# A change to a kernel

A Trainium2 kernel in raw Bass. Each change is traced through the code before it is run; then its result is given, and at the end why.

## The inputs

From the reference program:

~~~python
kernel_name = 'mk_gnn_preln_d4_gnn_r32_7fdc14'
~~~

The reference program's inputs, by name, type and shape:

~~~text
x: float32 [3125, 128]
src: int32 [53125]
dst: int32 [53125]
edge_type_8: int32 [53125]
edge_weight: float32 [53125]
L0_gnn_W1: float32 [128, 128]
L0_gnn_W2: float32 [128, 128]
L0_gnn_a_s: float32 [128]
L0_gnn_a_t: float32 [128]
L1_gnn_weight: float32 [4, 128, 128]
L1_gnn_w_comp: float32 [8, 4]
L1_gnn_root_weight: float32 [128, 128]
L1_gnn_bias: float32 [128]
L2_gnn_W1: float32 [128, 128]
L2_gnn_b1: float32 [128]
L2_gnn_g1: float32 [128]
L2_gnn_be1: float32 [128]
L2_gnn_W2: float32 [128, 128]
L2_gnn_b2: float32 [128]
L2_gnn_g2: float32 [128]
L2_gnn_be2: float32 [128]
L3_gnn_Wq1: float32 [128, 128]
L3_gnn_bq1: float32 [128]
L3_gnn_Wk1: float32 [128, 128]
L3_gnn_bk1: float32 [128]
L3_gnn_Wv1: float32 [128, 128]
L3_gnn_bv1: float32 [128]
L3_gnn_We1: float32 [1, 128]
L3_gnn_Ws1: float32 [128, 128]
L3_gnn_bs1: float32 [128]
L3_gnn_Wq2: float32 [128, 128]
L3_gnn_bq2: float32 [128]
L3_gnn_Wk2: float32 [128, 128]
L3_gnn_bk2: float32 [128]
L3_gnn_Wv2: float32 [128, 128]
L3_gnn_bv2: float32 [128]
L3_gnn_We2: float32 [1, 128]
L3_gnn_Ws2: float32 [128, 128]
L3_gnn_bs2: float32 [128]
~~~

## The kernel

This version passes the check below. Parts that the changes do not touch are left out, as marked.

~~~python
import concourse.bass as bass
from concourse import mybir
from contextlib import ExitStack
class Tally:
    def __init__(self, sem):
        self.sem, self.n, self.at = sem, 0, None
    def enter(self, i, per):
        self.at = (i, per, self.n)
    def leave(self, trips):
        _, per, start = self.at
        self.n, self.at = start + per * trips, None
    def leave_iteration(self):
        assert self.n - self.at[2] == self.at[1], (self.n - self.at[2], self.at[1])
# ... lines 14 to 17 left out
    def value(self):
        return self.n if self.at is None else self.at[0] * self.at[1] + self.n
def gnn_stack_kernel(nc, A, out):
# ... lines 21 to 23 left out
    N, D = A["x"].shape
    E = A["src"].shape[0]
    P = 128
    TPG, GPC = 4, 8
# ... lines 28 to 32 left out
    NP = NB * P
    NBK = -(-N // P)
    NV = NBK * P
# ... lines 36 to 40 left out
    RSLOTS = [24, 15, 15]
    FIRST_SLOT = [16, 0, 0]
    LAG = 12
    SBN = 3
# ... lines 45 to 47 left out
    NREL, NBASE = A["L1_gnn_w_comp"].shape
# ... lines 49 to 57 left out
    NSLOT = 5
    assert NP % NCH == 0 and NCH * TPC * P - E < P and TPC * HEADS == P
    ctx = ExitStack()
    with ctx:
# ... lines 62 to 72 left out
        rel_d = dram("relation_rows", (NV * NREL, D))
        gcn_d = dram("gcn_rows", (NV, D))
        kv_d = dram("key_value_rows", (NV, 2 * D))
        q0_d = dram("gat_target_scores", (NP, 4))
        q_d = dram("query_rows", (NP, 132))
# ... lines 78 to 137 left out
        Wr = sb("relation_weights", [P, NREL, D])
# ... lines 139 to 143 left out
        Rq = [sb(f"query_key_value_weights_{i}", [P, 388]) for i in range(2)]
        bq = [sb(f"query_key_value_bias_{i}", [P, 388]) for i in range(2)]
# ... lines 146 to 157 left out
        wcomp = sb("relation_coefficients", [P, NREL * NBASE])
        at_dinv = LRING * TPG * D
        at_stage = at_dinv + NP
        at_part = at_stage + 4096
        assert at_part + NV <= RSLOTS[1] * TPG * 2 * D and RSLOTS[0] * TPG * 132 <= RSLOTS[1] * TPG * 2 * D
        lrows = ring[:, 0:at_dinv].rearrange("p (t w) -> p t w", w=D)
        dinvT = ring[:, at_dinv:at_stage]
        stage = ring[:, at_stage:at_part]
# ... lines 166 to 191 left out
        QX = [ctx.enter_context(nc.psum_tensor(f"QX{i}", [P, TPG, 256], f32)) for i in range(2)]
# ... lines 193 to 196 left out
        QXf = [q[:].rearrange("p t w -> p (t w)") for q in QX]
        names = """query_pads_stored tstored0 tstored1 tstored2 tstored3 tstored4 staged_odd part_ready ext_zeroed edge_ready
# ... lines 199 to 205 left out
            delta_ready fac_psum ident_ready wprep_done we_ready r0_ready tab_kept rescaled gsum_done lin_used p_ready fac_ready msg_ready s_ready nu_ready nu_used factors_ready
            zeroed stats_ready sqrt_done norm_ready h_row hT_psum hT_block tab_psum staged stored0 stored1
            gcn_pre_psum gcn_pre_used
            blk_copied fin_psum fin_used ext_psum  deg_psum deg_sqrt
            gsum_psum gsum_ready gsq_ready gsqrt_done gcn_done    out_stored0  xo_ready
            numT_ready  hT_all deg_ready""".split()
        S = {n: sem(n) for n in names}
        gathered = [sem(f"gathered{g}") for g in range(max(RSLOTS))]
        lgathered = [sem(f"linear_gathered{g}") for g in range(LRING)]
        qwin_in = [sem(f"qwin_in{g}") for g in range(QS)]
# ... lines 216 to 227 stand in the diff
                slot = gi % slots
                of.update({b: gi for b in range(b0, b0 + m)})
                groups.append((slot, b0, m, count[slot]))
                count[slot] += 16 * PARTS[n]
                b0 += m
            assert b0 == NBK
# ... lines 234 to 245 stand in the diff
               dict(k=1, H=HEADS, table=kv_d, width=2 * D, win=q_d, ww=132, v0=D),
               dict(k=2, H=HEADS, table=kv_d, width=2 * D, win=q_d, ww=132, v0=D)]
        LIN = [dict(k=0, table=rel_d, idx=relI), dict(k=1, table=gcn_d, idx=srcI), dict(k=2, table=gcn_d, idx=srcI)]
        ORDER = ["att0", "lin0", "lin1", "lin2", "att1", "att2"]
        att_base = lambda a: a["k"] * NG
        last_step = NG + LAG + 2
        def in_slot(s, ring_size):
            return s // ring_size + 1
        def landed(k, s):
            slot = s % RSLOTS[k]
            before = sum(-(-(NG - slot) // RSLOTS[j]) for j in range(k) if slot < RSLOTS[j])
            return 16 * TPG * (before + in_slot(s, RSLOTS[k]))
        def rows_of(a, s):
            rows = ring[:, 0:RSLOTS[a["k"]] * TPG * a["width"]].rearrange("p (t w) -> p t w", w=a["width"])
            at = TPG * ((s + FIRST_SLOT[a["k"]]) % RSLOTS[a["k"]])
            return rows[:, at:at + TPG, :]
# ... lines 262 to 266 left out
        def load_values(engine, at, name, n, top):
            held = [engine.alloc_register(f"{name}_{t}") for t in range(n)]
            engine.load(held, at)
            return [engine.snap(r, donate=True, min_val=0, max_val=top) for r in held]
        @block.sync
        def _(sp):
# ... lines 273 to 281 left out
            for name, to in (("src", src_in.bitcast(i32)), ("edge_type_8", type_in.bitcast(i32)), ("edge_weight", ew_in)):
                sp.dma_start(to[:, 0:NCH - 1, :], A[name][0:full].rearrange("(c t p) -> t c p", t=TPC, p=P)
                             ).then_inc(S["edges_loaded"], 16)
                sp.dma_start(to[0:rows, NCH - 1, :], A[name][full:full + rows * P].rearrange("(t p) -> t p", p=P)
                             ).then_inc(S["edges_loaded"], 16)
                sp.dma_start(to[rows:rows + 1, NCH - 1, 0:E - full - rows * P],
# ... lines 288 to 292 left out
                for h in range(HEADS):
                    sp.dma_start(dst3[j].bitcast(i32)[TPC * h:TPC * h + TPC], v).then_inc(S["dst_loaded"], 16)
            bv = dpad[1:EP + 1].rearrange("(c t p) -> t c p", t=TPC, p=P)
            sp.dma_start(base_col.bitcast(i32), bv[:, :, 0]).then_inc(S["dst_loaded"], 16)
            sp.dma_start(baseI[:], dpad[1:EP + 1].rearrange("(g q) -> g q", q=P)[:, 0].unsqueeze(0)).then_inc(S["dst_loaded"], 16)
            sp.dma_start(nbI[:], dpad[0:EP].rearrange("(c q) -> c q", q=TPC * P)[:, 0].unsqueeze(0)).then_inc(S["dst_loaded"], 16)
            def store_tables(n, parts):
                for slot, b0, m, _ in STORE[n]:
                    if n == 3:
                        sp.wait_ge(S["staged"], STG[3] + (b0 + m + 1) // 2)
# ... lines 303 to 309 stand in the diff
                                     rows[:, :, off:off + width]).then_inc(S[f"tstored{slot}"], 16)
            def tables_stored(n):
                for slot in range(NSLOT):
                    sp.wait_ge(S[f"tstored{slot}"], TOTAL[n][slot])
            def attention_inputs(a):
                b, k = att_base(a), a["k"]
                row = 4 * a["ww"]
                win = a["win"].rearrange("n w -> (n w)").bitcast(u8)
                sp.wait_ge(S["offsets_ready"], 1 if k == 0 else 2)
                sp.wait_ge(S["spans_ready"], 1)
                def row_inputs(s):
                    half = s // 2 % 2
                    if s >= 4:
                        sp.wait_ge(S["st_ready"], b + s - 2)
                    sp.dma_start(drow_sb[:, half, :], drow[s * TPG * P:(s + 2) * TPG * P].unsqueeze(0).broadcast_to([P, 2 * TPG * P])
                                 ).then_inc(S[f"drow_in{half}"], 16)
                row_inputs(0)
                row_inputs(2)
                for s in range(NG):
                    if s % 2 == 0 and s + 4 < NG:
                        row_inputs(s + 4)
                    bases = load_values(sp, baseI[0:1, TPG * s:TPG * s + TPG], f"base_{k}_{s}", TPG, 4 * a["ww"] * N)
                    if s >= QS:
                        sp.wait_ge(S["expand_done"], b + s - QS + 1)
                    for t in range(TPG):
                        sp.dma_start(qwin[:, s % QS, t, 0:a["ww"]].bitcast(u8),
                                     win[ds(bases[t], P * row)].rearrange("(p w) -> p w", w=row)).then_inc(qwin_in[s % QS], 16)
            store_tables(0, [(att0_d, 132, 0), (q0_d, 4, 129)])
# ... lines 338 to 341 left out
            sp.dma_start(penrow_d[1].rearrange("c t -> t c"), prefB[0:TPC, :, 0]).then_inc(S["pen_stored"], 16)
            sp.wait_ge(S["pen_stored"], 16)
            sp.wait_ge(S["stored1"], 16)
            for h in range(HEADS):
                sp.dma_start(penF_row[:, :, h, 1:TPC + 1], penrow_d[0:1]).then_inc(S["pen_loaded"], 16)
                sp.dma_start(penB_in[:, :, h, 0:TPC - 1], penrow_d[1:2, :, 0:TPC - 1]).then_inc(S["pen_loaded"], 16)
            sp.wait_ge(S["stored0"], 16)
            tables_stored(0)
            sp.wait_ge(S["query_pads_stored"], 32)
            attention_inputs(ATT[0])
# ... lines 352 to 361 stand in the diff
            sp.wait_ge(S["xo_ready"], NBK)
            sp.dma_start(out[FULLB * P:N, :], xN[0:LASTROWS, FULLB, :]).then_inc(S["out_stored0"], 16)
            sp.wait_ge(S["out_stored0"], 16 * 6)
        @block.gpsimd
        def _(pool):
            own = Tally(S["pool_own"])
            pool.memset(xN[:, FULLB:NB, :], 0.0).then_inc(S["x_zeroed"], 1)
            pool.memset(pads_sb[0:1, 0:1], -1)
            pool.memset(pads_sb[0:1, 1:1 + P], N).then_inc(S["consts_ready"], 1)
            for to in (src_in.bitcast(i32), type_in.bitcast(i32), ew_in):
                last = pool.memset(to[:, NCH - 1, :], 0)
# ... lines 373 to 382 left out
            pool.memset(penB_in, -BIG)
            pool.memset(rin[:], -BIG)
            pool.memset(alphax[:], 0.0)
            pool.memset(after_row[:], -BIG)
            pool.memset(delta_ext0[:], 0.0)
            pool.memset(extS[:], 0.0).then_inc(S["consts_ready"], 1)
            def attention_gathers(n, a):
                for slot in range(NSLOT):
                    pool.wait_ge(S[f"tstored{slot}"], TOTAL[n][slot])
                slots = RSLOTS[a["k"]]
# ... lines 393 to 398 stand in the diff
                        pool.indirect_dma_start(
                            out=rows_of(a, s)[:, t, :], out_offset=None, in_=a["table"],
                            in_offset=bass.IndirectOffsetOnAxis(ap=srcI[:, TPG * s + t:TPG * s + t + 1].bitcast(u32), axis=0)
                        ).then_inc(gathered[s % slots], 16)
            def linear_gathers(n, p):
                for slot in range(NSLOT):
                    pool.wait_ge(S[f"tstored{slot}"], TOTAL[n][slot])
                for k in range(NG):
                    K = NG * p["k"] + k
                    if k >= LRING:
# ... lines 409 to 414 left out
            def edge_parts(j):
                pool.wait_ge(S["part_ready"], j + 1)
                for b0, b1 in ((0, 1), (1, 3), (3, 6), (6, 10), (10, 15), (15, 20), (20, NBK)):
                    m = b1 - b0
                    part = edge_part[:, b0:b1, :]
                    own.step(pool.tensor_tensor(
                        part.rearrange("p b (h d) -> p b h d", h=HEADS),
                        WeB[j][:].rearrange("p (h d) -> p h d", h=HEADS).unsqueeze(1).broadcast_to([P, m, HEADS, HD]),
                        exN2[:, b0:b1, 0:4].unsqueeze(3).broadcast_to([P, m, HEADS, HD]), ALU.mult))
                    pool.wait_ge(own.sem, own.value())
                    last = pool.tensor_tensor(part, part, brow[:, 1 + j, :].unsqueeze(1).broadcast_to([P, m, D]), ALU.add)
                    if j == 1:
                        own.step(last)
                        pool.wait_ge(own.sem, own.value())
                        last = pool.tensor_tensor(part, part, xN[:, b0:b1, :], ALU.add)
                    last.then_inc(S["edge_ready"], m)
            pool.wait_ge(S["idx_ready"], 1)
            attention_gathers(0, ATT[0])
            pool.wait_ge(S["fin_psum"], NBK)
            pool.memset(numS[:, 0:NV], 0.0).then_inc(S["zeroed"], 1)
            linear_gathers(1, LIN[0])
            pool.wait_ge(S["deg_psum"], 13)
            pool.memset(extS[:, 0:NV], 0.0).then_inc(S["ext_zeroed"], 1)
            linear_gathers(2, LIN[1])
# ... lines 439 to 451 stand in the diff
            own = Tally(S["act_own"])
            act.wait_ge(S["consts_ready"], 1)
            act.dma_start(dpad[0:1].unsqueeze(0), pads_sb[0:1, 0:1]).then_inc(S["pads_stored"], 16)
            act.dma_start(dpad[E + 1:EP + 2].unsqueeze(0), pads_sb[0:1, 1:EP + 2 - E]).then_inc(S["pads_stored"], 16)
            def load(dst, src):
                act.dma_start(dst, src).then_inc(S["weights_in1"], 16)
            load(W1nat, A["L0_gnn_W1"])
            load(W2nat, A["L0_gnn_W2"])
            load(acol[:, 0:1], A["L0_gnn_a_t"].unsqueeze(1))
            load(acol[:, 1:2], A["L0_gnn_a_s"].unsqueeze(1))
            load(g1nat, A["L2_gnn_W1"])
            load(g2nat, A["L2_gnn_W2"])
            for q in range(2):
                for m, x in enumerate("kvq"):
                    load(Rq[q][:, m * D:(m + 1) * D], A[f"L3_gnn_W{x}{q + 1}"])
                    load(bq[q][:, m * D:(m + 1) * D], A[f"L3_gnn_b{x}{q + 1}"].unsqueeze(0).broadcast_to([P, D]))
# ... lines 468 to 473 left out
            load(wcomp[:], A["L1_gnn_w_comp"].rearrange("r b -> (r b)").unsqueeze(0).broadcast_to([P, NREL * NBASE]))
# ... lines 475 to 481 left out
            act.dma_start(q_d[NV:NP, :], fill[0:NP - NV, 0:132]).then_inc(S["query_pads_stored"], 16)
            SC = HD ** -0.5
            act.wait_ge(S["wT_ready"], 1)
            act.copy(R0[:, 0:D], QXf[1][:, 0:D])
            act.copy(R0[:, D:D + 2], QXf[1][:, 3 * D:3 * D + 2]).then_inc(S["r0_ready"], 1)
            act.copy(G1T[:], QXf[1][:, D:2 * D])
            act.copy(G2T[:], QXf[1][:, 2 * D:3 * D])
            act.copy(wqT.rearrange("p a b -> p (a b)"), QXf[1][:, 512:768]).then_inc(S["wT_used"], 1)
            act.wait_ge(S["wmul_ready"], 1)
            for q in range(2):
                act.mul(Rq[q][:, 2 * D:3 * D], Rq[q][:, 2 * D:3 * D], SC)
                act.mul(Rq[q][:, 3 * D:3 * D + 4], QXf[0][:, 512 + 4 * q:516 + 4 * q], SC)
                act.mul(bq[q][:, 2 * D:3 * D], bq[q][:, 2 * D:3 * D], SC)
                act.mul(bq[q][:, 3 * D:3 * D + 4], QXf[0][:, 520 + 4 * q:524 + 4 * q], SC)
# ... lines 496 to 509 left out
            def stage_table(b, n):
                to, slot, before = staged_rows(n, b)
                act.wait_ge(S["tab_psum"], NBK * n + b + 1)
                act.wait_ge(S[f"tstored{slot}"], before)
                if n == 0:
                    act.copy(to[:, 0:132], QXf[b % 2][:, 0:132]).then_inc(S["tab_kept"], 1)
                elif n == 1:
                    act.copy(to, QXf[b % 2][:, 0:NREL * D]).then_inc(S["staged"], 1)
                else:
                    act.activation(to, QXf[b % 2][:, 0:D], ACT.Copy, scale=dinvN[:, b:b + 1]).then_inc(S["staged"], 1)
            def norm_tables(m, n):
                for i in range(STEPS):
                    for j in range(NBT):
                        if BATCH[j][1] == i + 1:
                            deviations(m, j)
                    if i - 1 in AT and n in (2, 4):
                        turned(AT[i - 1], m)
                    if i in AT:
                        normed(AT[i], m)
                    if i - 2 in AT and n in (0, 1, 2):
                        stage_table(AT[i - 2], n)
            def attention(a):
# ... lines 532 to 557 left out
                def edge_onehots(s):
                    to = Sb[:, s % SBN]
# ... lines 560 to 563 left out
                    for t in range(TPG):
                        last = act.activation(to[:, t, :], iota_j[:], ACT.Square,
# ... lines 566 to 568 left out
                    act.activation(to, to, ACT.Relu, bias=1.0, scale=-1.0).then_inc(S["s_ready"], 1)
# ... lines 570 to 581 left out
            norm_tables(0, 0)
            attention(ATT[0])
            act.wait_ge(S["deg_ready"], 1)
            act.activation(dinvN[:, 0:NBK], exN[:, 0:NBK, 2], ACT.Sqrt, bias=1.0).then_inc(S["deg_sqrt"], 1)
            norm_tables(1, 1)
            for j in range(13):
                act.wait_ge(S["deg_psum"], j + 1)
                act.activation(dinvT[:, j * 256:(j + 1) * 256], QXf[j % 2][:, 0:256], ACT.Sqrt, bias=1.0
                               ).then_inc(S["deg_sqrt"], 1)
            norm_tables(2, 2)
# ... lines 592 to 604 left out
            for q in range(NCHK):
                for b in range(CH[q][0] // P, CH[q][1] // P):
                    if b % 2 == 0:
                        stage_table(b, 3)
# ... lines 609 to 613 left out
            norm_tables(3, 4)
            attention(ATT[1])
            for b in range(NBK):
                turned(b, 4)
            attention(ATT[2])
        @block.vector
        def _(dve):
# ... lines 621 to 623 left out
            def tt(o, x, y, op):
                return dve.tensor_tensor(o, x, y, op)
# ... lines 626 to 642 left out
            for q in range(NBASE):
                for r in range(NREL):
# ... lines 645 to 647 left out
                    else:
                        last = dve.scalar_tensor_tensor(Wr[:, r, :], basisW[:, q, :], co, Wr[:, r, :], ALU.mult, ALU.add)
# ... lines 650 to 652 left out
            dve.scalar_tensor_tensor(relI[:, 0:T], srcI[:, 0:T], float(NREL), MTB[:, 0:T], ALU.mult, ALU.add)
            dve.tensor_copy(ewP[:], QXf[0][:, 0:T]).then_inc(S["idx_ready"], 1)
            dve.wait_ge(S["r0_ready"], 1)
            then(tt(R0[:, 130:131], R0[:, 128:129], R0[:, 129:130], ALU.add))
# ... lines 657 to 678 left out
                    dve.tensor_copy(hT[:, b * P:(b + 1) * P], HP[b % 2][:, 0:P]).then_inc(S["hT_block"], 1)
            def kept_rows(b):
                to, slot, before = staged_rows(0, b)
                dve.wait_ge(S["tab_kept"], b + 1)
                dve.tensor_copy(wx[:, b, :], QXf[b % 2][:, 0:D])
                tt(to[:, 132:133], to[:, 130:131], to[:, 131:132], ALU.max).then_inc(S["staged"], 1)
            def stage_table(b, n):
                to, slot, before = staged_rows(n, b)
                dve.wait_ge(S["tab_psum"], NBK * n + b + 1)
                dve.wait_ge(S[f"tstored{slot}"], before)
# ... lines 689 to 695 stand in the diff
                o = NU[b % 2][:, 0:P]
                if f == 0:
                    dve.scalar_tensor_tensor(tmpA[:, b % 2, :], wx[:, b, :], exN2[:, b, 1:2], o, ALU.mult, ALU.add
                                             ).then_inc(S["fin_used"], 1)
                    dve.wait_ge(S["fin_used"], b + 1)
                    then(dve.scalar_tensor_tensor(xb, tmpA[:, b % 2, :], exN2[:, b, 3:4], xb, ALU.mult, ALU.add))
                elif f == 1:
                    tt(tmpA[:, b % 2, :], o, brow[:, 0, :], ALU.add).then_inc(S["fin_used"], 1)
                    dve.wait_ge(S["fin_used"], NBK + b + 1)
                    then(dve.scalar_tensor_tensor(xb, tmpA[:, b % 2, :], 0.0, xb, ALU.max, ALU.add))
                else:
                    tt(xb, o, xb, ALU.add).then_inc(S["fin_used"], 1)
                    dve.wait_ge(S["fin_used"], 2 * NBK + b + 1)
            def norm_tables(f, m, n):
                for i in range(STEPS):
                    if i - 1 in AT and n in (0, 1):
                        turned(AT[i - 1], m, n)
                    if i < NBK:
                        if f is not None:
                            new_rows(i, f)
                        for j in range(NBT):
                            if BATCH[j][1] == i + 1:
                                batch_stats(j)
                        if i + 1 not in [e for s, e in BATCH]:
                            row_stats(i)
                    for j in range(NBT):
                        if BATCH[j][1] == i:
                            batch_factors(j, m)
                    if i - 2 in AT and n == 0:
                        kept_rows(AT[i - 2])
                    if i - 2 in AT and n == 4:
                        stage_table(AT[i - 2], n)
            def attention(a):
                k, b, cb, H = a["k"], att_base(a), a["k"] * NCH, a["H"]
                L3 = k > 0
                LN = P
# ... lines 732 to 738 stand in the diff
                then(dve.memset(rin[:], -BIG))
                held = {}
                def products(s):
                    dve.wait_ge(S["expand_done"], b + s + 1)
                    dve.wait_ge(gathered[s % RSLOTS[k]], landed(k, s))
                    tt(prod[:, s % 2, :].rearrange("p (t w) -> p t w", w=D), QX[s % 2][:, :, 0:D],
                       rows_of(a, s)[:, :, 0:D], ALU.mult).then_inc(S["k_used"], 1)
                def head_sums(s):
                    g = s % GPC
                    dve.wait_ge(S["k_used"], kb + s + 1)
                    d.step(dve.tensor_reduce(
                        alphax[:, :, TPG * g:TPG * g + TPG].rearrange("p h t -> p t h"),
                        prod[:, s % 2, :].rearrange("p (t h d) -> p t h d", t=TPG, h=HEADS), AX.X, ALU.add))
                def add_sums(s):
# ... lines 753 to 760 left out
                    tt(numS[:, w], numS[:, w], NU[s % 2][:], ALU.add).then_inc(S["nu_used"], 1)
                    dve.wait_ge(S["ex_ready"], b + s + 1)
                    tt(extS[0:ex, w], extS[0:ex, w], MTB[0:ex, 0:SPAN], ALU.add).then_inc(S["ex_used"], 1)
                def messages(s):
# ... lines 765 to 767 left out
                    if L3:
                        last = tt(msg[:, s % 2].rearrange("p t (h d) -> p t h d", h=H), v, f, ALU.mult)
# ... lines 770 to 774 left out
                def self_scores(c):
                    return QXf[c % 2][:, 0:4 * TPC].rearrange("p (t w) -> p t w", w=4)
                def scores(c):
                    if L3:
                        dve.wait_ge(S["qwe_kept"], kb + GPC * c + GPC)
                        then(tt(am[:], qwe[:, c % 2], ewP[:, c * TPC:(c + 1) * TPC].unsqueeze(1).broadcast_to([P, HEADS, TPC]), ALU.mult))
                        tt(alpha[:], am[:], alphax[:], ALU.add).then_inc(S["alpha_ready"], 1)
                    else:
# ... lines 783 to 786 left out
                        at = (GPC * c + FIRST_SLOT[k]) % RSLOTS[k] * TPG
                        rows = ring[:, 0:RSLOTS[k] * TPG * 132].rearrange("p (t w) -> p t w", w=132)
                        then(tt(qwe[:, 0, 0, :], rows[:, at:at + TPC, D], qx[:, :, 0], ALU.add))
                        then(dve.scalar_tensor_tensor(alpha[:, 0, :], qwe[:, 0, 0, :], 0.2, qwe[:, 0, 0, :], ALU.mult, ALU.max))
                        tt(alphax[:, 0, :], alpha[:, 0, :], qx[:, :, 3], ALU.max).then_inc(S["alpha_ready"], 1)
                def tile_scans(c):
                    dve.wait_ge(S["xT_ready"], cb + c + 1)
                    dve.tensor_tensor_scan(Fs[0:LN, :], fpen[:, c, :], MID[0:LN, 0:P], -BIG, ALU.add, ALU.max)
                    dve.tensor_tensor_scan(Bs[0:LN, ::-1], bpen[:, c, :], MID[0:LN, P - 1::-1], -BIG, ALU.add, ALU.max
                                           ).then_inc(S["scans_ready"], 1)
                def row_scans(c):
# ... lines 798 to 802 left out
                    then(dve.tensor_tensor_scan(flat(SF), penF, flat(rin), -BIG, ALU.add, ALU.max))
# ... lines 804 to 806 left out
                    then(dve.tensor_tensor_scan(sbk[:, ::-1], penB, MID[0:1, 2 * P + LN - 1:2 * P - 1:-1], -BIG,
                                                ALU.add, ALU.max))
                    dve.tensor_copy(byh(after_row)[:, :, 0:TPC - 1], byh(sbrow)[:, :, 1:TPC]).then_inc(S["rowscan_ready"], 1)
                def segment_maxima(c):
                    dve.wait_ge(S["cols_ready"], cb + c + 1)
                    dve.scalar_tensor_tensor(Ms[0:LN, :], prefF[:, c, :], MID[0:LN, 384:385], Fs[0:LN, :], ALU.add, ALU.max)
                    then(dve.scalar_tensor_tensor(M2s[0:LN, :], prefB[:, c, :], MID[0:LN, 385:386], Bs[0:LN, :], ALU.add, ALU.max))
                    tt(Ms[0:LN, :], Ms[0:LN, :], M2s[0:LN, :], ALU.max).then_inc(S["M_ready"], 1)
                def below_maxima(c):
                    dve.wait_ge(S["MT_ready"], cb + c + 1)
                    mt = MID[:, 0:LN].rearrange("p (h t) -> p h t", h=HEADS)
                    last = tt(am[:, 0:H, :], alpha[:, 0:H, :], mt[:, 0:H, :], ALU.subtract)
                    if not L3:
                        then(dve.tensor_copy(am[:, 2, :], mt[:, 0, :]))
                        last = tt(am[:, 1, :], self_scores(c)[:, :, 3], am[:, 2, :], ALU.subtract)
# ... lines 822 to 824 left out
                    then(tt(dl, rin[:, 0:H, 0].unsqueeze(1).broadcast_to([1, 2, H]), mnew, ALU.subtract))
# ... lines 826 to 831 left out
                def factors(c):
                    dve.wait_ge(S["p_ready"], cb + c + 1)
                    if L3:
                        tt(pe8[:, c % 2, HEADS:2 * HEADS, :], pe8[:, c % 2, 0:HEADS, :],
                           ewP[:, c * TPC:(c + 1) * TPC].unsqueeze(1).broadcast_to([P, HEADS, TPC]), ALU.mult)
                    else:
                        tt(pe8[:, c % 2, 1, :], pe8[:, c % 2, 1, :], startP[:, c * TPC:(c + 1) * TPC], ALU.mult)
# ... lines 839 to 863 left out
            def linear(p):
                for slot in range(NSLOT):
                    dve.wait_ge(S[f"tstored{slot}"], TOTAL[1 + p["k"]][slot])
# ... lines 867 to 869 left out
                def onehots(k):
# ... lines 871 to 873 left out
                    tt(Sl[:, k % GPC], iota_j[:].unsqueeze(1).broadcast_to([P, TPG, P]),
# ... lines 875 to 878 left out
                for k in range(NG):
# ... lines 880 to 893 left out
                    tt(numS[:, w], numS[:, w], NU[k % 2][:], ALU.add).then_inc(S["lin_used"], 1)
# ... lines 895 to 901 left out
            norm_tables(None, 0, 0)
            dve.wait_ge(S["dst_loaded"], NDL)
            i3 = [x.bitcast(i32) for x in dst3]
            then(tt(dst_rel, i3[1][0:TPC], base_col.bitcast(i32).unsqueeze(2).broadcast_to([TPC, NCH, P]), ALU.subtract))
            dve.tensor_copy(drow_out, dst_rel)
            tt(dst3[0], i3[1], i3[0], ALU.not_equal)
            then(tt(dst3[2], i3[1], i3[2], ALU.not_equal))
            dve.tensor_scalar(nbI[:], nbI[:], 0, None, ALU.max)
            dve.tensor_scalar(cont_row[:], dst3[0][0:1, :, 0], -1.0, 1.0, ALU.mult, ALU.add).then_inc(S["lanes_ready"], 1)
            dve.tensor_scalar(fpen[:], dst3[0], -BIG, None, ALU.mult)
            then(dve.tensor_scalar(bpen[:, :, ::-1], dst3[2], -BIG, None, ALU.mult))
            for c in range(NCH):
                dve.tensor_tensor_scan(prefF[:, c, :], ones_f[:], fpen[:, c, :], 0.0, ALU.mult, ALU.add)
                last = dve.tensor_tensor_scan(prefB[:, c, ::-1], ones_f[:], bpen[:, c, :], 0.0, ALU.mult, ALU.add)
            last.then_inc(S["lanes_ready"], 1)
            then(dve.tensor_copy(tile_f, baseI[:]))
            dve.tensor_scalar(baseI[:], tile_f, 4.0 * ATT[0]["ww"], None, ALU.mult).then_inc(S["offsets_ready"], 1)
# ... lines 919 to 921 left out
            then(tt(tf, tf, span_f.unsqueeze(2).broadcast_to([1, NG, TPG]), ALU.subtract))
# ... lines 923 to 932 left out
            attention(ATT[0])
# ... lines 934 to 937 left out
            dve.tensor_scalar(baseI[:], offsets_f, float(ATT[1]["ww"] // ATT[0]["ww"]), None, ALU.mult).then_inc(S["offsets_ready"], 1)
            dve.tensor_copy(sel_deg, ident[0:8, 2:3].broadcast_to([8, P])).then_inc(S["deg_ready"], 1)
            then(dve.tensor_scalar(exN2[:, 0:NBK, 0], exN[:, 0:NBK, 0], 0.0, None, ALU.is_equal))
            then(tt(exN2[:, 0:NBK, 1], exN[:, 0:NBK, 1], exN2[:, 0:NBK, 0], ALU.add))
            then(tt(exN2[:, 0:NBK, 2], exN[:, 0:NBK, 0], exN2[:, 0:NBK, 1], ALU.add))
# ... lines 943 to 945 left out
            norm_tables(0, 1, 1)
            linear(LIN[0])
            dve.memset(done_mark[:], 0.0).then_inc(S["numT_ready"], 1)
            norm_tables(1, 2, 2)
            def graph_layer(j):
                for q in range(NCHK):
                    dve.wait_ge(S["gcn_pre_psum"], NCHK * j + q + 1)
                    w = slice(*CH[q])
                    tt(numS[:, w], QXf[q % 2][:, 0:CH[q][1] - CH[q][0]], dinvT[:, w], ALU.mult).then_inc(S["gcn_pre_used"], 1)
                linear(LIN[1 + j])
                tt(numS[:, N:NV], numS[:, N:NV], dinvT[:, N:NV], ALU.mult)
# ... lines 957 to 960 left out
                dve.scalar_tensor_tensor(small[:, 1:2], bc, float(N), small[:, 0:1], ALU.mult, ALU.add
                                         ).then_inc(S["gsum_done"], 1)
                dve.wait_ge(S["gsum_psum"], 2 * j + 1)
                dve.scalar_tensor_tensor(small[:, 2:3], MTB[:, 0:1], -1.0 / (N * D), bc, ALU.mult, ALU.add).then_inc(S["gsq_ready"], 1)
                dve.wait_ge(S["gsqrt_done"], j + 1)
                then(dve.reciprocal(small[:, 5:6], small[:, 4:5]))
                then(tt(small[:, 6:7], small[:, 5:6], gc, ALU.mult))
                dve.scalar_tensor_tensor(small[:, 7:8], small[:, 2:3], small[:, 6:7], bec, ALU.mult, ALU.add
                                         ).then_inc(S["gsq_ready"], 1)
            graph_layer(0)
# ... lines 971 to 977 stand in the diff
                    dve.wait_ge(S["edge_ready"], j * NBK + next(e for e in (1, 3, 6, 10, 15, 20, NBK) if e > b))
                rden = exN2[:, b, 4:8].unsqueeze(2).broadcast_to([P, HEADS, HD])
                tt(tmpA[:, b % 4, :].rearrange("p (h d) -> p h d", h=HEADS),
                   NU[b % 2][:, 0:P].rearrange("p (h d) -> p h d", h=HEADS), rden, ALU.mult)
                tt(tmpB[:, b % 4, :], QXf[b % 2][:, 512:512 + D], edge_part[:, b, :], ALU.add).then_inc(S["fin_used"], 1)
            def summed_rows(b, j):
                dve.wait_ge(S["fin_used"], (3 + j) * NBK + b + 1)
                if j == 0:
                    if b >= 2:
                        dve.wait_ge(S["hT_psum"], 4 * NBK + b - 1)
                    tt(hrow[:, b % 2, :], tmpA[:, b % 4, :], tmpB[:, b % 4, :], ALU.add).then_inc(S["h_row"], 1)
                else:
                    tt(xN[:, b, :], tmpA[:, b % 4, :], tmpB[:, b % 4, :], ALU.add).then_inc(S["xo_ready"], 1)
            for j in range(2):
                attention(ATT[1 + j])
                dve.memset(done_mark[:], 0.0).then_inc(S["numT_ready"], 1)
                extras()
                then(dve.tensor_scalar(exN2[:, 0:NBK, 0:4], exN[:, 0:NBK, 0:4], 1e-30, None, ALU.max))
                then(dve.reciprocal(exN2[:, 0:NBK, 4:8], exN2[:, 0:NBK, 0:4]))
                tt(exN2[:, 0:NBK, 0:4], exN[:, 0:NBK, 4:8], exN2[:, 0:NBK, 4:8], ALU.mult).then_inc(S["part_ready"], 1)
                for i in range(NBK + 5):
                    if i < NBK:
                        scaled_rows(i, j)
# ... lines 1001 to 1007 stand in the diff
            def mm(o, l, r, start=True, stop=True):
                return pe.matmul(o, l, r, start=start, stop=stop)
            pe.wait_ge(S["ident_ready"], 1)
            pe.wait_ge(S["src_ready"], 2)
            for x, to in ((src_in, MID[:]), (type_in, MTB[:]), (ew_in, QXf[0])):
                for c in range(NCH):
                    last = pe.transpose(to[:, TPC * c:TPC * (c + 1)], x[:, c, :], I[0:TPC, 0:TPC])
                last.then_inc(S["lanesT_ready"], 1)
            pe.wait_ge(S["weights_in1"], 16 * NWEIGHTS)
            pe.transpose(QXf[1][:, 0:D], W1nat, I[:])
            pe.transpose(QXf[1][:, D:2 * D], g1nat, I[:])
            pe.transpose(QXf[1][:, 2 * D:3 * D], g2nat, I[:])
            mm(QXf[1][:, 3 * D:3 * D + 1], W1nat, acol[:, 0:1])
            mm(QXf[1][:, 3 * D + 1:3 * D + 2], W2nat, acol[:, 1:2])
            for q in range(2):
                last = pe.transpose(QXf[1][:, 512 + D * q:512 + D * (q + 1)], Rq[q][:, 2 * D:3 * D], I[:])
# ... lines 1024 to 1026 left out
            for q in range(2):
                mm(QXf[0][:, 512 + 4 * q:516 + 4 * q], wqT[:, q, :], WeH8[q][:, 4:8])
                last = mm(QXf[0][:, 520 + 4 * q:524 + 4 * q], hrow[:, q, :], WeH8[q][:, 4:8])
            last.then_inc(S["wmul_ready"], 1)
            pe.wait_ge(S["wprep_done"], 1)
            pe.wait_ge(S["idx_ready"], 1)
            pe.wait_ge(S["r0_ready"], 2)
            def turn(b, m):
                pe.wait_ge(S["h_row"], NBK * m + b + 1)
                if b >= 2:
# ... lines 1037 to 1050 stand in the diff
                    last = mm(QXf[k][:, 0:132], h, R0[:])
                elif n == 1:
                    w = Wr[:].rearrange("p r d -> p (r d)")
                    mm(QXf[k][:, 0:512], h, w[:, 0:512])
                    last = mm(QXf[k][:, 512:1024], h, w[:, 512:1024])
# ... lines 1056 to 1062 stand in the diff
                    if f < 2 or f > 2:
                        pe.wait_ge(S["numT_ready"], (1, 2, None, 3, 4)[f])
                if f == 2:
                    pe.wait_ge(S["hT_all"], NCHK + b * P // 512 + 1)
                if b >= 2:
                    pe.wait_ge(S["fin_used"], NBK * f + b - 1)
                w = slice(b * P, (b + 1) * P)
                o = NU[b % 2][:, 0:P]
                if f == 1:
                    mm(o, numT[:, w], I[:], stop=False)
                    last = mm(o, hT[:, w], rootW[:], start=False)
                else:
                    last = pe.transpose(o, hT[:, w] if f == 2 else numT[:, w], I[:])
                    if f > 2:
                        last = mm(QXf[b % 2][:, 512:512 + D], hT[:, w], Wsk[f - 3][:])
                last.then_inc(S["fin_psum"], 1)
            def norm_tables(f, m, n):
                for i in range(STEPS):
                    if f is not None and i < NBK:
                        finish_block(i, f)
                    if i - 1 in AT:
                        table_block(AT[i - 1], m, n)
                    if i in AT:
                        turn(AT[i], m)
            def offsets(s, name):
                return [0] + load_values(pe, tile_offI[0:1, TPG * s:TPG * s + TPG], f"{name}_{s}", TPG, SPAN - P)[1:]
            def clear(bank, rows):
                mm(bank[0:rows, 0:SPAN], zeros_w[:, 0:rows],
                   fpen[:, 0:TPG, :].rearrange("q c p -> q (c p)"), True, False)
            def attention(a):
# ... lines 1093 to 1097 left out
                def expand(s):
# ... lines 1099 to 1106 left out
                    for t in range(TPG):
                        to = QX[s % 2][:, t, 0:132] if L3 else QXf[c % 2][:, 4 * (TPG * g + t):4 * (TPG * g + t) + 4]
                        last = mm(to, onehot_of(k, s)[:, t * P:(t + 1) * P], qwin[:, s % QS, t, 0:a["ww"]])
# ... lines 1110 to 1114 left out
                def tile_ends(c):
                    pe.wait_ge(S["scans_ready"], cb + c + 1)
                    mm(MID[0:1, P:2 * P], Fs[:, P - 1:P], I[:])
                    mm(MID[0:1, 2 * P:3 * P], Bs[:, 0:1], I[:]).then_inc(S["rows_ready"], 1)
                def tile_starts(c):
                    pe.wait_ge(S["rowscan_ready"], cb + c + 1)
                    mm(MID[:, 384:385], before_row[:], ones_row[:, 0:1])
                    mm(MID[:, 385:386], after_row[:], ones_row[:, 0:1]).then_inc(S["cols_ready"], 1)
# ... lines 1123 to 1125 left out
                def spread_changes(c):
                    pe.wait_ge(S["delta_ready"], cb + c + 1)
                    mm(MID[:, 386:387], delta_feat[:], ones_row[:, 0:1])
                    mm(MID[0:ex, 387:388], (delta_ext3 if L3 else delta_ext0)[:, 0:ex], ones_row[:, 0:1]
                       ).then_inc(S["fac_psum"], 1)
                def node_sums(s):
# ... lines 1132 to 1136 left out
                    for t in range(TPG):
                        last = mm(NU[s % 2][:, ds(off[t], P)], msg[:, s % 2, t, :], Sb[:, s % SBN, t, :], False, t == TPG - 1)
# ... lines 1139 to 1142 left out
                    for t in range(TPG):
                        last = mm(MTB[0:ex, ds(off[t], P)], pe8[:, c % 2, 0:ex, TPG * g + t], Sb[:, s % SBN, t, :], False, t == TPG - 1)
# ... lines 1145 to 1155 left out
            def linear(p):
                for k in range(NG):
# ... lines 1158 to 1164 left out
                    for t in range(TPG):
                        last = mm(NU[k % 2][:, ds(off[t], P)], lrows[:, TPG * (K % LRING) + t, :], Sl[:, k % GPC, t, :],
# ... lines 1167 to 1173 left out
            def self_loops(j):
                for q in range(NCHK):
                    if q > 1:
                        pe.wait_ge(S["gcn_pre_used"], NCHK * j + q - 1)
                    if q == 0:
                        pe.wait_ge(S["staged"], STG[3 + j])
                        if j == 1:
                            pe.wait_ge(S["staged_odd"], NBK // 2)
                    mm(QXf[q % 2][:, 0:CH[q][1] - CH[q][0]], (G1T, G2T)[j][:], hT[:, CH[q][0]:CH[q][1]]
                       ).then_inc(S["gcn_pre_psum"], 1)
            def graph_sums(j):
                pe.wait_ge(S["gsum_done"], j + 1)
                mm(MTB[:, 0:1], ones_f[:], small[:, 1:2]).then_inc(S["gsum_psum"], 1)
                pe.wait_ge(S["gsum_ready"], 2 * j + 2)
                mm(MTB[:, 1:2], ones_f[:], small[:, 3:4]).then_inc(S["gsum_psum"], 1)
            norm_tables(None, 0, 0)
            pe.wait_ge(S["lanes_ready"], 1)
            for x, to in ((dst_rel, NU[0][:]), (dst3[0][0:TPC], NU[1][:])):
                for c in range(NCH):
                    last = pe.transpose(to[:, TPC * c:TPC * (c + 1)], x[:, c, :], I[0:TPC, 0:TPC])
                last.then_inc(S["lanesT_ready"], 1)
            pe.wait_ge(S["spans_ready"], 1)
            attention(ATT[0])
            transposes_of_extras(0)
            norm_tables(0, 1, 1)
            pe.wait_ge(S["staged"], STG[2])
            for q in range(13):
                pe.wait_ge(S["deg_sqrt"], max(q, 1))
                mm(QXf[q % 2][:, 0:256], sel_deg, extT[:, 256 * q:256 * q + 256]).then_inc(S["deg_psum"], 1)
            linear(LIN[0])
            norm_tables(1, 2, 2)
            self_loops(0)
            linear(LIN[1])
            graph_sums(0)
            for b in range(NBK):
                table_block(b, None, 3)
# ... lines 1210 to 1225 stand in the diff
                finish_block(i, 4)
def kernel(**inputs):
    import numpy as _np
    import concourse.bacc as _bacc
    from concourse import mybir as _mybir
    from concourse.bass_utils import run_bass_kernel_spmd as _run
    nc = _bacc.Bacc("TRN2", target_bir_lowering=False, num_devices=1)
    arrays, args = {}, {}
    for name, value in inputs.items():
        a = _np.ascontiguousarray(value)
# ... lines 1236 to 1241 left out
~~~

## The check

Each version is built for the chip and then run in the instruction-level simulator with its race detector on. The run must end, and the outputs must be finite and agree with the reference within bounds. A version can fail by a data race, a semaphore race, a deadlock, NaN or inf, wrong values, a read of memory that it has not written, or a refusal by the build. The simulator fills memory that was never written with NaN and refuses most reads of bytes that still belong to an earlier tile.

## Change 1, to the kernel above

~~~diff
--- before.py
+++ after.py
@@ -216,12 +216,14 @@
         NDL = 16 * (3 * HEADS + 3)
         NWEIGHTS = 6 + 2 * 11 + 4 + 6
         SBASE = [0, 4 * NG, 5 * NG, NG, 2 * NG, 3 * NG]
-        TABW = [133, NREL * D, D, D, 388, 388]
-        GROUPS = [[5] * 5, [1] * NBK, [5, 5, 5, 5, 3, 2], [5, 5, 5, 5, 3, 2], [2] * 12 + [1], [2] * 12 + [1]]
-        PARTS = [2, 1, 1, 1, 2, 2]
+        KV, QUERY = (4, 6), (5, 7)
+        TABW = [133, NREL * D, D, D] + 2 * [2 * D, 132]
+        GROUPS = [[5] * 5, [1] * NBK, [5, 5, 5, 5, 3, 2], [5, 5, 5, 5, 3, 2]] + 4 * [[2] * 12 + [1]]
+        PARTS = [2, 1, 1, 1] + 4 * [1]
+        STAGE_AT = [0, 0, 0, 0] + 2 * [0, NSLOT * 2 * 2 * D]
         STORE, TOTAL, OF_BLOCK = [], [], []
         count = [0] * NSLOT
-        for n in range(6):
+        for n in range(8):
             slots = min(NSLOT, 4096 // (TABW[n] * GROUPS[n][0]))
             b0, groups, of = 0, [], {}
             for gi, m in enumerate(GROUPS[n]):
@@ -234,12 +236,12 @@
             STORE.append(groups)
             OF_BLOCK.append(of)
             TOTAL.append(list(count))
-        STG = [0, NBK, 2 * NBK, 3 * NBK, 3 * NBK + (NBK + 1) // 2, 4 * NBK + (NBK + 1) // 2]
+        STG = [0, NBK, 2 * NBK] + [3 * NBK] + [n * NBK + (NBK + 1) // 2 for n in range(3, 7)]
         CH = [(q, min(q + 512, NV)) for q in range(0, NV, 512)]
         NCHK = len(CH)
         def staged_rows(n, b):
             slot, b0, m, before = STORE[n][OF_BLOCK[n][b]]
-            at = (slot * GROUPS[n][0] + b - b0) * TABW[n]
+            at = STAGE_AT[n] + (slot * GROUPS[n][0] + b - b0) * TABW[n]
             return stage[:, at:at + TABW[n]], slot, before
         block = ctx.enter_context(nc.Block())
         ATT = [dict(k=0, H=1, table=att0_d, width=132, win=q0_d, ww=4, v0=0),
@@ -303,7 +305,7 @@
                         sp.wait_ge(S["staged_odd"], (b0 + m) // 2)
                     else:
                         sp.wait_ge(S["staged"], STG[n] + b0 + m)
-                    at = slot * GROUPS[n][0] * TABW[n]
+                    at = STAGE_AT[n] + slot * GROUPS[n][0] * TABW[n]
                     rows = stage[:, at:at + m * TABW[n]].rearrange("p (b w) -> p b w", w=TABW[n])
                     for table, width, off in parts:
                         sp.dma_start(table[b0 * P:(b0 + m) * P, :].rearrange("(b p) d -> p b d", p=P),
@@ -352,10 +354,11 @@
             store_tables(1, [(rel_d.rearrange("(n r) d -> n (r d)", r=NREL), NREL * D, 0)])
             store_tables(2, [(gcn_d, D, 0)])
             store_tables(3, [(gcn_d, D, 0)])
-            for n, a in ((4, ATT[1]), (5, ATT[2])):
-                store_tables(n, [(kv_d, 2 * D, 0), (q_d, 132, 2 * D)])
-                tables_stored(n)
-                attention_inputs(a)
+            for j in range(2):
+                store_tables(KV[j], [(kv_d, 2 * D, 0)])
+                store_tables(QUERY[j], [(q_d, 132, 0)])
+                tables_stored(QUERY[j])
+                attention_inputs(ATT[1 + j])
             for b0, b1 in ((0, 6), (6, 12), (12, 18), (18, 22), (22, FULLB)):
                 sp.wait_ge(S["xo_ready"], b1)
                 sp.dma_start(out[b0 * P:b1 * P, :].rearrange("(b p) d -> p b d", p=P), xN[:, b0:b1, :]).then_inc(S["out_stored0"], 16)
@@ -393,6 +396,9 @@
                 for s in range(NG):
                     if a["k"] == 0 and s == slots - FIRST_SLOT[0]:
                         pool.wait_ge(S["prep_done"], 1)
+                    if a["k"] and s == at_stage // (TPG * a["width"]):
+                        for slot in range(NSLOT):
+                            pool.wait_ge(S[f"tstored{slot}"], TOTAL[n + 1][slot])
                     if s >= slots:
                         pool.wait_ge(S["msg_ready"], att_base(a) + s - slots + 1)
                     for t in range(TPG):
@@ -439,13 +445,13 @@
             linear_gathers(3, LIN[2])
             pool.wait_ge(S["hT_all"], 2 * NCHK)
             pool.memset(numS[:, 0:NV], 0.0).then_inc(S["zeroed"], 1)
-            attention_gathers(4, ATT[1])
+            attention_gathers(KV[0], ATT[1])
             edge_parts(0)
             pool.wait_ge(S["ext_psum"], 2)
             pool.memset(extS[:, 0:NV], 0.0).then_inc(S["ext_zeroed"], 1)
             pool.wait_ge(S["fin_psum"], 4 * NBK)
             pool.memset(numS[:, 0:NV], 0.0).then_inc(S["zeroed"], 1)
-            attention_gathers(5, ATT[2])
+            attention_gathers(KV[1], ATT[2])
             edge_parts(1)
         @block.scalar
         def _(act):
@@ -689,7 +695,8 @@
                 if n == 3:
                     dve.tensor_scalar(to, QXf[b % 2][:, 0:D], dinvN[:, b:b + 1], None, ALU.mult).then_inc(S["staged_odd"], 1)
                 else:
-                    tt(to, QXf[b % 2][:, 0:388], bq[n - 4][:], ALU.add).then_inc(S["staged"], 1)
+                    j, at = (n - 4) // 2, (n - 4) % 2 * 2 * D
+                    tt(to, QXf[(b + (n in QUERY)) % 2][:, 0:TABW[n]], bq[j][:, at:at + TABW[n]], ALU.add).then_inc(S["staged"], 1)
             def new_rows(b, f):
                 xb = xN[:, b, :]
                 dve.wait_ge(S["fin_psum"], NBK * f + b + 1)
@@ -732,7 +739,7 @@
                 kb = (k - 1) * NG
                 ex = 8 if L3 else 3
                 for slot in range(NSLOT):
-                    dve.wait_ge(S[f"tstored{slot}"], TOTAL[(0, 4, 5)[k]][slot])
+                    dve.wait_ge(S[f"tstored{slot}"], TOTAL[((0,) + QUERY)[k]][slot])
                 if L3:
                     dve.wait_ge(S["zeroed"], 2 + k)
                     dve.wait_ge(S["ext_zeroed"], k)
@@ -971,7 +978,11 @@
             for b in range(1, NBK, 2):
                 stage_table(b, 3)
             graph_layer(1)
-            norm_tables(2, 3, 4)
+            norm_tables(2, 3, KV[0])
+            def query_tables(j):
+                for b in range(NBK):
+                    stage_table(b, QUERY[j])
+            query_tables(0)
             def scaled_rows(b, j):
                 dve.wait_ge(S["fin_psum"], (3 + j) * NBK + b + 1)
                 if b == 0 or b in (1, 3, 6, 10, 15, 20):
@@ -1001,7 +1012,9 @@
                     if 0 <= i - 1 < NBK:
                         summed_rows(i - 1, j)
                     if j == 0 and 0 <= i - 4 < NBK:
-                        stage_table(i - 4, 5)
+                        stage_table(i - 4, KV[1])
+                if j == 0:
+                    query_tables(1)
         @block.tensor
         def _(pe):
             I = ident
@@ -1037,14 +1050,14 @@
                     pe.wait_ge(S["hT_block"], NBK * m + b - 1)
                 pe.transpose(HP[b % 2][:, 0:P], hrow[:, b % 2, :], I[:]).then_inc(S["hT_psum"], 1)
             def table_block(b, m, n):
-                k = b % 2
+                k = (b + (n in QUERY)) % 2
                 if n == 3:
                     pe.wait_ge(S["hT_all"], b * P // 512 + 1)
                     if b >= 2:
                         pe.wait_ge(S["staged_odd"] if k else S["staged"], b // 2 + (0 if k else STG[3]))
                 else:
                     pe.wait_ge(S["hT_block"], NBK * m + b + 1)
-                    if b >= 2:
+                    if b >= 2 or n in QUERY:
                         pe.wait_ge(S["staged"], STG[n] + b - 1)
                 h = blkT[:, k, :] if n == 0 else hT[:, b * P:(b + 1) * P]
                 if n == 0:
@@ -1056,7 +1069,8 @@
                 elif n in (2, 3):
                     last = mm(QXf[k][:, 0:D], h, (G1T, G2T)[n - 2][:])
                 else:
-                    last = mm(QXf[k][:, 0:388], h, Rq[n - 4][:])
+                    j, at = (n - 4) // 2, (n - 4) % 2 * 2 * D
+                    last = mm(QXf[k][:, 0:TABW[n]], h, Rq[j][:, at:at + TABW[n]])
                 last.then_inc(S["tab_psum"], 1)
             def finish_block(b, f):
                 if b == 0:
@@ -1210,16 +1224,20 @@
             self_loops(1)
             linear(LIN[2])
             graph_sums(1)
-            norm_tables(2, 3, 4)
+            norm_tables(2, 3, KV[0])
+            for b in range(NBK):
+                table_block(b, 3, QUERY[0])
             attention(ATT[1])
             transposes_of_extras(1)
             for i in range(NBK + 4):
                 if i < NBK:
                     finish_block(i, 3)
                 if 0 <= i - 3 < NBK:
-                    table_block(i - 3, 4, 5)
+                    table_block(i - 3, 4, KV[1])
                 if 0 <= i - 2 < NBK:
                     turn(i - 2, 4)
+            for b in range(NBK):
+                table_block(b, 4, QUERY[1])
             attention(ATT[2])
             transposes_of_extras(2)
             for i in range(NBK):
~~~

### Trace

1. Hunks in order.
- H1: tables become 8; `KV=(4,6)`, `QUERY=(5,7)`; `TABW` 256/132; `PARTS` 1; `STAGE_AT` 0 for KV, 2560 for QUERY.
- H2: `STG` gets 8 entries; `staged_rows` adds `STAGE_AT[n]`.
- H3: `store_tables` adds `STAGE_AT[n]`.
- H4: SP stores KV, then QUERY, waits `tables_stored(QUERY[j])`.
- H5: Pool adds `tstored` waits at `s == at_stage // (TPG * width)`.
- H6: gathers called with `KV[j]`.
- H7: DVE `stage_table` reads `QXf[(b + (n in QUERY)) % 2]` and a slice of `bq[j]`.
- H8: DVE attention waits on `TOTAL[QUERY]`.
- H9, H10: DVE `query_tables(0)`, `query_tables(1)`.
- H11, H12: PE `table_block` bank parity, `staged` wait, slice of `Rq[j]`.
- H13: PE query loops.

2. Sizes. Groups sum to NBK = 25; `P == TPC * HEADS` and 2·D + 132 = 388 give D = 128. KV: `4096 // 512` = 8, so slots = 5, staging columns 0..2560. QUERY: `4096 // 264` = 15, slots = 5, columns 2560..3880, inside the 4096 of `stage`. The regions are disjoint. `Rq[j][:, 256:388]` and `bq[j][:, 256:388]` are the old columns stored with `off = 2*D`, so `q_d` gets the same content. ACT still passes 4 to `norm_tables(3, 4)`, which equals `KV[0]`.

3. `STG` = [0, 25, 50, 75, 88, 113, 138, 163]. `staged` counts: tables 0–2 give 75, table 3 gives 13 on ACT (88), then tables 4, 5, 6, 7 give 25 each on DVE in that order: 113, 138, 163, 188. Index 4 = 88 matches the old value used by `self_loops(1)`. `tab_psum` waits `NBK * n + b + 1`; PE emits tables 4, 5, 6, 7 in order, so table 5 block 0 is increment 126 = 125 + 1. Both counters line up.

4. PSUM banks at KV → QUERY. KV block 24 sits in `QXf[0]`, block 23 in `QXf[1]`. QUERY b=0 has k=1 and waits `staged ≥ 113 − 1 = 112`, which is KV block 23 staged; b=1 has k=0 and waits 113, KV block 24 staged. b=2 (k=1) waits 114, QUERY block 0. b=24 waits 136, QUERY block 22, same parity. For j=1: 162 and 163, likewise. DVE reads the same parity. Columns 0..132 and 0..256 lie in the first bank. `finish_block(i,3)` writes columns 512.., the second bank, and none follow in the query loop. Closed.

5. After the query loop PE enters `attention(ATT[1])`, whose `expand` writes `QX[s % 2]` while DVE might still read QUERY blocks 23, 24. `expand`'s waits are in lines 1099–1106, left out. It reads `qwin`, which SP loads only after `tables_stored(5)`, which follows `staged ≥ 138`; the data dependency on `qwin_in` carries the order.

6. KV[1] blocks 0, 1 carry no `staged` wait (b<2, n=6 not in QUERY); they follow the whole of attention 1 on PE, whose `expand` writes were consumed by `products`, and `hT_block` for m=4 depends on DVE's `summed_rows`, later than those reads. Unchanged order.

7. Slot counters. `count` is cumulative across tables. Let c be `TOTAL[3][slot]`. Table 4 has 13 groups: slot 0 takes gi 0, 5, 10 (before c, c+16, c+32), total c+48; slots 3, 4 take two each. Table 5 group 0: slot 0, before = c+48. DVE staging QUERY b=0 waits `tstored0 ≥ c+48`, so all slot-0 KV stores have landed; only then `staged` reaches 114, 115 and SP, waiting `STG[5] + 0 + 2 = 115`, issues the QUERY store on `tstored0`. Per slot, one DMA is in flight at a time: each store needs staging that waited for the previous count. These waits have a unique meaning. No cycle: SP issues KV group 10 at `staged ≥ 110`, group 12 at 113, both before QUERY staging.

8. Pool's opening wait in `attention_gathers(4, …)`: `tstored{slot} ≥ TOTAL[4][slot]`. Can another increment meet it? The QUERY store on a slot is issued only after DVE saw c+48, so the value cannot reach c+48 by QUERY increments. New fact: the semaphore is now incremented past Pool's threshold (to c+64) with no edge from Pool's wait. The Trainium skill, "DMA: Bandwidth & Descriptors", warns of two DMAs in flight on one semaphore; here the later DMA is issued after the earlier one's full count, so that case does not arise. The threshold is met first by the KV store on every schedule.

9. Ring overlap. `stage` lies in `ring[at_stage:at_part]`, and attention gathers write `ring[:, 0:15·1024]`. Gathers now begin while QUERY staging runs. Gather s writes columns s·1024..(s+1)·1024 (FIRST_SLOT 0). The first slot holding `at_stage` is `at_stage // 1024`, which is below 15 by the assert `at_part + NV <= 15360`; there Pool waits `TOTAL[n+1]`, all QUERY stores landed, so DVE writes and DMA reads of `stage` are finished. Later s come after that wait on the same queue. The wait is conservative, since QUERY columns start 2560 higher. `TOTAL[5]`, `TOTAL[7]` exist.

10. Slots below `at_stage` cover `lrows` and `dinvT`. `lrows` readers: PE `linear(LIN[2])`, before KV table blocks, hence before KV stores. `dinvT` readers: DVE `graph_layer(1)`, before `norm_tables(2,3,KV[0])`. Both precede `TOTAL[4]`. For j=1 those slots held attention-1 rows, read by DVE `products`/`messages`/`scores`, all earlier on DVE than KV[1] staging; the same chain as before through `tstored`.

11. `edge_part`: its definition is left out; `at_part` is above `at_stage`, so if it lives there its slots are gathered after the H5 wait. Its readers `scaled_rows(·,0)` end at i=24, before `query_tables(1)`, so the QUERY-stored wait covers them. KV[1] staging into `stage[0:2560]` during j=0 keeps the old timing; QUERY columns 2560..3880 were inside the old 0..3880 span and are written later than before.

12. DRAM. `kv_d` rewrite (table 6) waits `staged ≥ 140`, after DVE's attention 1 consumed all gathers. `q_d` rewrite follows SP's `attention_inputs(ATT[1])` and DVE attention 1, which waited `expand_done` for all windows. `q_d` reads follow `tables_stored(QUERY[j])`. `kv_d` reads follow Pool's `TOTAL[KV]`. The totals for QUERY include KV by step 7.

13. Deadlock? Pool blocks at the H5 wait until QUERY is stored; QUERY staging needs only PE `hT_block` (already met: m=3 or 4, b+1) and `staged`, not Pool. For j=1, `scaled_rows` needs `edge_ready` from `edge_parts(0)`, which precedes the gathers on Pool. DVE attention's `zeroed` memsets also precede. `hT` is not rewritten between KV and QUERY blocks: the next `turned(b, 4)` needs `h_row` from after attention 1. No cycle found.

14. Weighing. Counters, banks and staging regions agree. The riskiest new access is the early gather into ring slots overlapping `stage`, closed by `pool.wait_ge(S[f"tstored{slot}"], TOTAL[n + 1][slot])` at `s == at_stage // (TPG * a["width"])`. The residual risk is a semaphore-race report from step 8. The forecast is a pass.

Verdict before the run: it passes the check (chance of passing: 77 in 100).

### Result

The version passed the check. It also gave the right result on a Trainium2 chip.

## Why change 1 passed

A near version failed with a data race:

~~~text
PsumBankConflict: PSUM bank conflict (core 0): DVE READ(QX0) and the earlier PE WRITE(QX0) both use PSUM bank 0, partitions 0-31, and nothing orders them: the earlier instruction is PE instruction #3603 and engine DVE is only synchronized with PE instructions through #3602.
Prior Instruction I-38852 :  PE Matmult wait:S[staged]>=112 out=[dt.float32@QX0_set:[[1024, 128], [1, 132]]] in=[dt.float32@query_key_value_weights_0_set+256:[[388, 128], [1, 132]], dt.float32@h_transposed_set:[[3328, 128], [1, 128]]] start_tensor_calc=True stop_tensor_calc=True tile_size=(128, 128) tile_position=(0, 0)  update:S[tab_psum]++1
[cut]
~~~

From that version to this one:

~~~diff
--- before.py
+++ after.py
@@ -697,5 +697,5 @@
                 else:
                     j, at = (n - 4) // 2, (n - 4) % 2 * 2 * D
-                    tt(to, QXf[b % 2][:, 0:TABW[n]], bq[j][:, at:at + TABW[n]], ALU.add).then_inc(S["staged"], 1)
+                    tt(to, QXf[(b + (n in QUERY)) % 2][:, 0:TABW[n]], bq[j][:, at:at + TABW[n]], ALU.add).then_inc(S["staged"], 1)
             def new_rows(b, f):
                 xb = xN[:, b, :]
@@ -1051,5 +1051,5 @@
                 pe.transpose(HP[b % 2][:, 0:P], hrow[:, b % 2, :], I[:]).then_inc(S["hT_psum"], 1)
             def table_block(b, m, n):
-                k = b % 2
+                k = (b + (n in QUERY)) % 2
                 if n == 3:
                     pe.wait_ge(S["hT_all"], b * P // 512 + 1)
~~~

The tightest place is the hand-over of the `QX` banks from the last key/value block to the first query block. `table_block` waits `staged >= STG[n] + b - 1`, which frees the bank read two stagings earlier, so banks must alternate without a break. NBK is 25, so key/value block 24 sits in `QXf[0]`, and its staging raises `staged` from 112 to 113.

In the near version `k = b % 2` put query block 0 in `QXf[0]` too, behind `STG[5] - 1` = 112, which covers only blocks 0 to 23. The message shows that matmul: `wait:S[staged]>=112`, output `QX0`, 132 columns, `query_key_value_weights_0_set+256`. The message is cut before the DVE instruction, but the counts fix it. At `staged` = 112 one key/value staging is left, and every query staging waits on `tab_psum` for this matmul or a later one. The DVE read of `QX0` is therefore the last key/value staging, block 24, whose `tab_psum` wait covers nothing after that block's matmul.

`k = (b + (n in QUERY)) % 2` moves query block 0 to `QXf[1]`, freed at 112 by block 23; block 1 takes `QXf[0]` at 113. DVE's `QXf[(b + (n in QUERY)) % 2]` reads the matching bank. For j = 1 the values are 162 and 163.

The deciding rule is in the Trainium skill, "PSUM — Partial Sum Buffer": two engines on one bank and quadrant at once collide, so a semaphore must order them. The message applies the same rule. The near version on a chip: not run.

The trace in hindsight. Step 4 decided it: it matched the waits 112 and 113 to key/value blocks 23 and 24 under the shifted parity, which is where the near version broke. Step 14 named the early gather over `stage` as riskiest instead of this hand-over.

Two details are wrong without changing the verdict. Step 10 lists `scores` among the readers of the attention-1 rows, but `scores` reads `ring` only when `L3` is false. Step 13 says query staging needs only `hT_block` and `staged`, but `stage_table` also waits on `tstored{slot}`, which SP's stores raise, as step 7 shows.

Step 4 assumed `AT` runs in block order, step 5 assumed `expand` waits on `qwin_in`, step 10 listed `lrows` and `dinvT` readers from printed lines only, and step 11 guessed where `edge_part` lives; all rest on left-out lines. The pass settles, for the checker, step 8's doubt about `tstored` rising past Pool's threshold, and no race was reported at the places of steps 5, 10 and 11.

To carry over. When a second pass is appended onto a two-bank PSUM rotation guarded by a counter wait of the form `STG[n] + b - 1`, compute which bank the last block of the first pass holds and which count frees it. With an odd block count, either the parity carries over into the new pass or the first wait is one short.
